# A change to a kernel

A Trainium2 kernel in raw Bass. Each change is traced through the code before it is run; then its result is given, and at the end why.

## The inputs

The reference program's inputs, by name, type and shape:

~~~text
x: float32 [4096, 512]
adj: int32 [4096, 4096]
L0_gnn_Wq: float32 [512, 512]
L0_gnn_bq: float32 [512]
L0_gnn_Wk: float32 [512, 512]
L0_gnn_bk: float32 [512]
L0_gnn_Wv: float32 [512, 512]
L0_gnn_bv: float32 [512]
L0_gnn_Wo: float32 [512, 512]
L0_gnn_bo: float32 [512]
L0_gnn_W1: float32 [2048, 512]
L0_gnn_b1: float32 [2048]
L0_gnn_W2: float32 [512, 2048]
L0_gnn_b2: float32 [512]
L0_gnn_ln1_g: float32 [512]
L0_gnn_ln1_b: float32 [512]
L0_gnn_ln2_g: float32 [512]
L0_gnn_ln2_b: float32 [512]
~~~

## The kernel

This version passes the check below. Parts that the changes do not touch are left out, as marked.

~~~python
import numpy as np
import concourse.bass as bass
from concourse import mybir
from contextlib import ExitStack
F32 = mybir.dt.float32
BF16 = mybir.dt.bfloat16
F16 = mybir.dt.float16
I32 = mybir.dt.int32
U32 = mybir.dt.uint32
ALU = mybir.AluOpType
ACT = mybir.ActivationFunctionType
AX = mybir.AxisListType
P = 128
N = 4096
D = 512
H = 8
DK = D // H
F = 2048
EPS = 1e-5
SCALE = DK ** -0.5
CD = D // P
CF = F // P
T = N // P
# ... lines 24 to 34 stand in the diff
LO = 64
HI = N // LO
REC_K, REC_ADJ, REC_REL, REC = 0, CK, 2 * CK, 3 * CK
REC_TILE = N // CK
def wait_alone(engine, passed, *waits):
# ... lines 40 to 46 stand in the diff
        ps = lambda name, shape: ctx.enter_context(nc.psum_tensor(f"qkv_{name}", shape, F32))
        w = [sb(f"w_{n}", [P, CD, D]) for n in "qkv"]
        bq = sb("bq", [P, CD])
        x = [sb(f"x_{b}", [P, CD, G]) for b in range(2)]
        q = [sb(f"q_{b}", [P, TG, CD, P]) for b in range(2)]
        kv = [sb(f"kv_{b}", [P, TG, 2, D]) for b in range(2)]
# ... lines 53 to 56 left out
        iota = sb("iota", [P, P])
        column = sb("column", [P, 1])
        iota_item = sb("iota_item", [P, IMAX])
# ... lines 60 to 67 left out
        before = sb("before", [P, TG])
# ... lines 69 to 72 left out
        hi = sb("hi", [P, T * B])
        lo = sb("lo", [P, T * B])
        oh_hi = [sb(f"oh_hi_{b}", [P, B, HI], F16) for b in range(2)]
        oh_lo = [sb(f"oh_lo_{b}", [P, B, LO], F16) for b in range(2)]
        oh_n = [sb(f"oh_n_{b}", [P, B, LO], F16) for b in range(2)]
        node = sb("node", [HI, T, LO])
        TQ = T // 4
# ... lines 80 to 88 stand in the diff
        cum = sb("cum", [P, T])
        rnd = sb("rnd", [P, IMAX // NB])
        q_ps = ps("q_ps", [P, 2, G])
        kv_ps = ps("kv_ps", [P, 4, D])
        l_ps = ps("l_ps", [P, 2, 512])
        BASE = 256
# ... lines 95 to 108 left out
        chain = sem("chain")
        placed = sem("placed")
        rec_done, rec_out = sem("rec_done"), sem("rec_out")
        passed = sem("passed")
        block = ctx.enter_context(nc.Block())
        @block.sync
        def _(sp):
            def load(t, half, n):
                src = a["adj_tab"][bass.ds(t * N, N), :].rearrange("(p b) q -> p b q", b=B)
                sp.dma_start(adj[:, n, :, :], src[:, half * HALF:(half + 1) * HALF, :]).then_inc(adj_in[n], 16)
            for n, name in enumerate(("wqT", "wkT", "wvT")):
                sp.dma_start(w[n][:, :, :], a[name].rearrange("(c p) o -> p c o", p=P)).then_inc(w_in, 16)
            sp.dma_start(bq[:, :], a["bq"]).then_inc(w_in, 16)
            for n in range(4):
                load(n // 2, n % 2, n)
            with sp.Fori(1, T // 2) as pair:
                for n in range(4):
                    wait_alone(sp, passed, (red_done, pair * 4 + n - 3))
                    load(pair * 2 + n // 2, n % 2, n)
            for n in range(4):
                sp.wait_ge(rec_done, n + 1)
                sp.dma_start(rec_tab[0:T * REC_TILE, :].rearrange("(t h r) w -> h t (r w)", h=HI, r=LO // CK)[:, n * TQ:(n + 1) * TQ, :],
                             rec[:, :, :, :].rearrange("h t r w -> h t (r w)")).then_inc(rec_out, 16)
            sp.wait_ge(rec_done, 5)
            sp.dma_start(rec_tab[T * REC_TILE:T * REC_TILE + P, :], pad[:, :]).then_inc(rec_out, 16)
            sp.wait_ge(rec_out, 16 * 5)
            for b in range(2):
                sp.wait_ge(q_out[b], 16 * NG // 2)
                sp.wait_ge(kv_out[b], 16 * NG // 2)
        @block.gpsimd
        def _(pool):
# ... lines 140 to 142 left out
            def store(g, b):
                wait_alone(pool, passed, (q_done, (g + 1) * CD))
                pool.dma_start(q_tab[bass.ds(g * G, G), :].rearrange("(t p) f -> p t f", p=P),
                               q[b][:, :, :, :].rearrange("p t c q -> p t (c q)")).then_inc(q_out[b], 16)
                wait_alone(pool, passed, (kv_done, (g + 1) * 2 * TG))
                pool.dma_start(kv_tab[bass.ds(g * G, G), :].rearrange("(t p) f -> p t f", p=P),
                               kv[b][:, :, :, :].rearrange("p t c q -> p t (c q)")).then_inc(kv_out[b], 16)
            def numbers(batch):
                for i in range(TG):
                    wait_alone(pool, passed, (lo_done, batch * TG + i + 1))
# ... lines 153 to 176 left out
        def _(pe):
            pe.wait_ge(w_in, 16 * 4)
            def lists(batch, i):
# ... lines 180 to 184 left out
                for n in range(B):
                    mm = pe.matmul(l_ps[0:HI, b, 0:LO], oh_hi[b][:, n, :], oh_n[b][:, n, :], start=n == 0, stop=n == B - 1)
                mm.then_inc(list_sum, 1)
            def group(g, b):
                first = isinstance(g, int) and g == 0
                pe.wait_ge(x_in[b], g * 8 + 16 - 8 * b)
                for c in range(CD):
                    if not (first and c < 2):
                        pe.wait_ge(q_done, g * CD + c - 1)
                    for i in range(CD):
                        mm = pe.matmul(q_ps[:, c % 2, :], w[0][:, i, c * P:(c + 1) * P], x[b][:, i, :],
                                       start=i == 0, stop=i == CD - 1)
                    mm.then_inc(q_sum, 1)
                for t in range(TG):
                    for n in range(2):
# ... lines 200 to 202 left out
                        for i in range(CD):
                            mm = pe.matmul(kv_ps[:, at % 4, :], x[b][:, i, t * P:(t + 1) * P], w[1 + n][:, i, :],
# ... lines 205 to 253 left out
        def _(dve):
            at = 0
            def link(ins):
                nonlocal at
                at = at + 1
                ins.then_inc(chain, 1)
                dve.wait_ge(chain, at)
# ... lines 261 to 266 left out
            def flags(t, n, seen):
                dve.wait_ge(adj_in[n], seen * 16 + 16)
                dve.tensor_reduce(red[:, n, :], adj[:, n, :, :], AX.X, ALU.max, apply_absolute_value=True).then_inc(red_done, 1)
# ... lines 270 to 272 left out
            def one_hot(batch, i):
# ... lines 274 to 276 left out
                wide = lambda ap: ap[:, bass.ds(t * B, B)].unsqueeze(2).broadcast_to([P, B, LO])
                counted = iota[:, 0:LO].unsqueeze(1).broadcast_to([P, B, LO])
                dve.tensor_tensor(oh_lo[b][:, :, :], wide(lo), counted, ALU.is_equal).then_inc(lo_done, 1)
                dve.tensor_tensor(oh_hi[b][:, :, :], wide(hi), counted, ALU.is_equal).then_inc(hi_done, 1)
            def places(n):
# ... lines 282 to 286 left out
                dve.tensor_reduce(cnt[:, :], marks, AX.X, ALU.add).then_inc(cnt_done, 1)
# ... lines 288 to 296 left out
                dve.tensor_copy(hi[:, bass.ds(n * (TG * B), TG * B)], flat(part_i)).then_inc(chain, 1)
                link(dve.tensor_scalar(place_i[:, :, :], place_i[:, :, :], LO - 1, None, op0=ALU.bitwise_and))
                dve.wait_ge(chain, at + 1)
                dve.tensor_copy(lo[:, bass.ds(n * (TG * B), TG * B)], flat(place_i)).then_inc(placed, 1)
# ... lines 301 to 312 left out
            with dve.Fori(2, NG) as n:
                batch(n)
            at = batch_from + NG * LINKS
            for i in range(TG):
                one_hot(NG - 1, i)
            link(dve.tensor_scalar(gi[:, :], total[:, :], float(KEYS - 1), None, op0=ALU.add))
# ... lines 319 to 327 stand in the diff
            link(dve.tensor_scalar(it_t0, it_nth, float(P), None, op0=ALU.mult))
            link(dve.scalar_tensor_tensor(it_t0, it_tile, float(REC_TILE), it_t0, op0=ALU.mult, op1=ALU.add))
# ... lines 330 to 337 stand in the diff
            link(dve.tensor_scalar(rounds[:, 1:2], gf[:, 0:1], -1.0, None, op0=ALU.add))
            link(dve.memset(pad[:, REC_K:REC_ADJ], 0))
            link(dve.memset(pad[:, REC_ADJ:REC_REL], T * N))
            link(dve.memset(pad[:, REC_REL:REC].bitcast(F32), -1.0))
            for n in range(4):
                last = (n + 1) * TQ
# ... lines 344 to 350 left out
                link(dve.tensor_tensor(r0, slot[:, :].unsqueeze(1).broadcast_to([HI, TQ, LO]), col(total[0:HI, n * TQ:last]), ALU.is_lt))
                link(dve.scalar_tensor_tensor(nd, nd, float(N // 2 + 1), r0, op0=ALU.add, op1=ALU.mult))
                link(dve.tensor_scalar(part(REC_K), r4(nd), -1.0, 0.0, op0=ALU.add, op1=ALU.max))
                link(dve.tensor_scalar(r0, nd, 0.0, None, op0=ALU.is_equal))
                link(dve.tensor_tensor(r0, r0, col(tile_c[:, 1, n * TQ:last]), ALU.mult))
                link(dve.tensor_tensor(r1, nd, col(tile_c[:, 0, n * TQ:last]), ALU.add))
                link(dve.tensor_tensor(part(REC_ADJ), r4(r0), r4(r1), ALU.add))
# ... lines 358 to 364 stand in the diff
        ps = lambda name, shape: ctx.enter_context(nc.psum_tensor(f"att_{name}", shape, F32))
        sem = lambda name: ctx.enter_context(nc.semaphore(f"att_{name}"))
        sems = lambda name: [sem(f"{name}_{b}") for b in range(NB)]
        ident = sb("ident", [P, P])
        iota = sb("iota", [P, P])
        bk = sb("bk", [P, CD])
        index = ring("index", [P, 2], I32)
        index_out = ring("index_out", [P, 1], I32)
        rec = ring("rec", [P, REC], I32)
        kv = ring("kv", [P, CK, 2 * D])
        adj = ring("adj", [P, CK, P], I32)
        qT = ring("qT", [P, CD, P])
        maskT = ring("maskT", [P, CK, P])
# ... lines 378 to 398 stand in the diff
        index_done = sem("index_done")
        out_index = sem("out_index")
        ctx_stored = sem("ctx_stored")
        maskT_done = sem("maskT_done")
        tr_done = sem("tr_done")
        tr_read = sem("tr_read")
        s_done = sem("s_done")
        s_read = sem("s_read")
        stat_done = sem("stat_done")
        alpha_done = sem("alpha_done")
        p_done = sem("p_done")
        pT_done = sem("pT_done")
# ... lines 411 to 423 stand in the diff
                self.i = self.k * NB + self.b
                self.first = isinstance(self.k, int) and self.k == 0
                self.uses = self.k * 16 + 16
            def ahead(self, n):
                return Item(self.k, self.b + n)
        def each_step(engine, step, count):
# ... lines 430 to 435 left out
        def _(sp):
            sp.dma_start(ident[:, :], ident_in).then_inc(const_in, 16)
            sp.dma_start(iota[:, :], iota_in).then_inc(const_in, 16)
            sp.dma_start(bk[:, :], b_k).then_inc(const_in, 16)
        @block.gpsimd
        def _(pool):
            count = pool.value_load(rounds[0:1, 0:1], min_val=2, max_val=ROUNDS)
            last = pool.value_load(rounds[0:1, 1:2], min_val=1, max_val=ROUNDS - 1)
            def gather(out, src, index):
                return pool.indirect_dma_start(out=out, out_offset=None, in_=src,
                                               in_offset=bass.IndirectOffsetOnAxis(ap=index.bitcast(U32), axis=0))
            def load_rec(it):
                if not it.first:
                    wait_alone(pool, passed,
# ... lines 450 to 454 left out
                wait_alone(pool, passed, (index_done, it.i + 1))
                gather(rec[it.b][:, :], rec_tab, index[it.b][:, 0:1]).then_inc(rec_in[it.b], 16)
            def load_adj(it):
                wait_alone(pool, passed, (rec_in[it.b], it.uses))
                for c in range(CK):
# ... lines 460 to 485 stand in the diff
            load(Item(0, 1))
# ... lines 487 to 493 stand in the diff
                    wait_alone(pool, passed, (kv_in[b], (count + 1) * (16 * CK)), (q_in[b], count * 16 + 16))
        @block.tensor
        def _(pe):
            pe.wait_ge(const_in, 48)
            count = pe.value_load(rounds[0:1, 0:1], min_val=2, max_val=ROUNDS)
            def unless_first(it, before, value, semaphore):
                if not (it.first and it.b == 0 and before < 2):
                    pe.wait_ge(semaphore, value)
            def tr(it, n):
                if n == 0:
                    pe.wait_ge(maskT_done, it.i + 1)
                if n == 1:
                    pe.wait_ge(kv_in[it.b], it.uses * CK)
                if n == 0 and not (it.first and it.b == 0):
# ... lines 508 to 555 stand in the diff
            act.wait_ge(const_in, 48)
            count = act.value_load(rounds[0:1, 0:1], min_val=2, max_val=ROUNDS)
# ... lines 558 to 614 stand in the diff
                dve.wait_ge(chain, at)
            def masks(it, at):
                dve.wait_ge(rec_in[it.b], it.uses)
                dve.wait_ge(adj_in[it.b], it.uses * CK)
                if not it.first:
                    dve.wait_ge(tr_done, (it.i - NB) * TR + 1)
                for c in range(CK):
                    dve.scalar_tensor_tensor(maskT[it.b][:, c, :], iota[:, :], rec[it.b][:, REC_REL + c:REC_REL + c + 1].bitcast(F32),
                                             adj[it.b][:, c, :], op0=ALU.is_equal, op1=ALU.add).then_inc(chain, 1)
# ... lines 624 to 682 stand in the diff
def feed_forward(nc, x_rows, ctx_rows, woT, w1T, w2T, b_v, b_o, b_1, b_2, g_1, be_1, g_2, be_2, ident_in, out):
    with ExitStack() as ctx:
        sb = lambda name, shape, dt=F32: ctx.enter_context(nc.sbuf_tensor(f"ff_{name}", shape, dt))
        sem = lambda name: ctx.enter_context(nc.semaphore(f"ff_{name}"))
        ident = sb("ident", [P, P])
        wo = sb("wo", [P, CD, D])
        w1 = sb("w1", [P, CD, F])
        w2 = sb("w2", [P, CF, D])
        b1 = sb("b1", [P, CF])
# ... lines 692 to 698 stand in the diff
        h1T = sb("h1T", [P, CD, G])
        hid = sb("hid", [P, CF, G])
        ob = sb("ob", [P, TG, D])
        bn = sb("bn", [P, TG, 6])
        mv = sb("mv", [P, TG, 2])
# ... lines 704 to 709 left out
        tr_ps = ctx.enter_context(nc.psum_tensor("ff_tr_ps", [P, 2, G], F32))
        row_ps = ctx.enter_context(nc.psum_tensor("ff_row_ps", [P, 4, D], F32))
        hid_ps = ctx.enter_context(nc.psum_tensor("ff_hid_ps", [P, 2, G], F32))
        w_in = sem("w_in")
        cx_in = [sem(f"cx_in_{b}") for b in range(2)]
        x_in = sem("x_in")
        tr_done, tr_read = sem("tr_done"), sem("tr_read")
        row_done, row_read = sem("row_done"), sem("row_read")
        hid_done, hid_read = sem("hid_done"), sem("hid_read")
# ... lines 719 to 724 stand in the diff
        block = ctx.enter_context(nc.Block())
        first = lambda g: isinstance(g, int) and g == 0
        @block.sync
        def _(sp):
            sp.dma_start(ident[:, :], ident_in).then_inc(w_in, 16)
            sp.dma_start(wo[:, :, :], woT.rearrange("(c p) o -> p c o", p=P)).then_inc(w_in, 16)
            for n, v in enumerate((b_o, g_1, be_1, b_2, g_2, be_2)):
                sp.dma_start(vec[:, n, :], v.rearrange("(a o) -> a o", a=1).broadcast_to([P, D])).then_inc(w_in, 16)
            sp.dma_start(b1[:, :], b_1).then_inc(w_in, 16)
            sp.dma_start(bv[:, :], b_v).then_inc(w_in, 16)
# ... lines 735 to 742 stand in the diff
                sp.dma_start(xr[:, :, :], rows(x_rows, g)).then_inc(x_in, 16)
            def store(g):
                wait_alone(sp, passed, (ob_done, (g + 1) * TG))
                sp.dma_start(rows(out, g), ob[:, :, :]).then_inc(stored, 16)
            load(0, 0)
            load_x(0)
            sp.dma_start(w1[:, :, :], w1T.rearrange("(c p) o -> p c o", p=P)).then_inc(w_in, 16)
            sp.dma_start(w2[:, :, :], w2T.rearrange("(c p) o -> p c o", p=P)).then_inc(w_in, 16)
# ... lines 751 to 760 left out
            sp.wait_ge(stored, 16 * NG)
# ... lines 762 to 768 left out
        def _(pe):
            pe.wait_ge(w_in, 16 * 12)
            def tr(at, src, c):
                if not (isinstance(at, int) and at < 2):
                    pe.wait_ge(tr_read, at - 1)
                for t in range(TG):
# ... lines 775 to 783 stand in the diff
                        pe.wait_ge(row_read, row_at(g, 0, t) - 1)
                    for i in range(CD):
                        mm = pe.matmul(row_ps[:, t % 2, :], cxT[:, i, t * P:(t + 1) * P], wo[:, i, :],
                                       start=i == 0, stop=i == CD - 1)
                    mm.then_inc(row_done, 1)
            def hidden(g, b):
# ... lines 790 to 793 left out
                pe.wait_ge(tr_read, (g + 1) * 2 * CD)
                for f in range(CF):
                    pe.wait_ge(hid_read, g * CF + f + 1)
                    for i in range(CD):
                        mm = pe.matmul(hid_ps[:, f % 2, :], w1[:, i, f * P:(f + 1) * P], h1T[:, i, :],
                                       start=i == 0, stop=i == CD - 1)
                    mm.then_inc(hid_done, 1)
            def out_rows(g):
                pe.wait_ge(hid_read, (g + 1) * CF + 2)
                for t in range(TG):
                    pe.wait_ge(row_read, row_at(g, 1, t) - 1)
                    for i in range(CF):
                        mm = pe.matmul(row_ps[:, 2 + t % 2, :], hid[:, i, t * P:(t + 1) * P], w2[:, i, :],
                                       start=i == 0, stop=i == CF - 1)
                    mm.then_inc(row_done, 1)
# ... lines 809 to 821 left out
        def _(act):
# ... lines 823 to 825 left out
            def tr(g, kind, out):
                for c in range(CD):
                    act.wait_ge(tr_done, g * 2 * CD + kind * CD + c + 1)
                    bias = bv[:, c:c + 1] if kind == 0 else zero[:, :]
                    act.activation(out[:, c, :], tr_ps[:, c % 2, :], ACT.Identity, bias=bias).then_inc(tr_read, 1)
            def root(g, kind, t):
                mean_var, rstd = ((mv, rs), (mv2, rs2))[kind]
                act.wait_ge(var_done, row_at(g, kind, t) + 1)
                act.activation(rstd[:, t, :], mean_var[:, t, 1:2], ACT.Sqrt, bias=eps[:, :]).then_inc(root_done, 1)
# ... lines 835 to 845 left out
            def hidden(g):
# ... lines 847 to 852 left out
                for f in range(CF):
                    act.wait_ge(hid_done, g * CF + f + 1)
                    act.activation(hid[:, f, :], hid_ps[:, f % 2, :], ACT.Relu, bias=b1[:, f:f + 1]).then_inc(hid_read, 1)
# ... lines 856 to 867 left out
        def _(dve):
# ... lines 869 to 871 left out
            def norm(at, rows, out, stat, mean_var, rstd, gain, shift, sem_done, root_at):
                def link(ins):
                    nonlocal at
                    at = at + 1
                    ins.then_inc(chain, 1)
                    dve.wait_ge(chain, at)
                at = at + 1
                dve.bn_stats(stat, rows).then_inc(chain, 1)
                wait_alone(dve, passed, (chain, at))
                dve.bn_aggr(mean_var, stat).then_inc(var_done, 1)
                dve.wait_ge(root_done, root_at)
                link(dve.reciprocal(rstd, rstd))
                link(dve.tensor_scalar(rows, rows, mean_var[:, 0:1], rstd, op0=ALU.subtract, op1=ALU.mult))
                link(dve.tensor_tensor(rows, rows, vec[:, gain, :], ALU.mult))
                dve.tensor_tensor(out, rows, vec[:, shift, :], ALU.add).then_inc(sem_done, 1)
            CH1 = 6
            def chain_at(g, kind, t):
# ... lines 889 to 894 stand in the diff
                    dve.tensor_tensor(xr[:, t, :], xr[:, t, :], vec[:, BO, :], ALU.add).then_inc(chain, 1)
                    dve.wait_ge(chain, at + 1)
                    dve.wait_ge(row_done, row_at(g, 0, t) + 1)
                    dve.tensor_tensor(xr[:, t, :], xr[:, t, :], row_ps[:, t % 2, :], ALU.add).then_inc(row_read, 1)
                    dve.wait_ge(row_read, row_at(g, 0, t) + 1)
                    if t == 0 and not (isinstance(g, int) and g < 2):
                        dve.wait_ge(tr_done, (g - 1) * 2 * CD)
                    norm(at + 1, xr[:, t, :], h1[b][:, t, :], bn[:, t, :], mv[:, t, :], rs[:, t, :], G1, BE1, h1_done, row_at(g, 0, t) + 1)
                    dve.wait_ge(h1_done, g * TG + t + 1)
                    dve.sem_inc(chain, 1)
            def out_rows(g, b):
                for t in range(TG):
                    at = chain_at(g, 1, t)
                    dve.tensor_tensor(h1[b][:, t, :], h1[b][:, t, :], vec[:, B2, :], ALU.add).then_inc(chain, 1)
                    dve.wait_ge(chain, at + 1)
                    dve.wait_ge(row_done, row_at(g, 1, t) + 1)
                    dve.tensor_tensor(h1[b][:, t, :], h1[b][:, t, :], row_ps[:, 2 + t % 2, :], ALU.add).then_inc(row_read, 1)
# ... lines 912 to 915 left out
                    dve.sem_inc(chain, 1)
# ... lines 917 to 922 left out
            attn_rows(NG - 1, 1)
            out_rows(NG - 2, 0)
            out_rows(NG - 1, 1)
def layer(nc, a):
    dram = lambda name, shape, dt=F32: nc.dram_tensor(name, shape, dt, kind="Internal").ap()
# ... lines 928 to 939 stand in the diff
    p = np.arange(P)
    t = np.arange(T)
    own = p[:, None] * B // P == t[None, :]
    return {
        "ident": np.eye(P, dtype=np.float32),
        "iota": np.tile(np.arange(P, dtype=np.float32), (P, 1)),
        "iota_item": np.tile(np.arange(IMAX, dtype=np.float32), (P, 1)),
# ... lines 947 to 976 left out
~~~

## The check

Each version is built for the chip and then run in the instruction-level simulator with its race detector on. The run must end, and the outputs must be finite and agree with the reference within bounds. A version can fail by a data race, a semaphore race, a deadlock, NaN or inf, wrong values, a read of memory that it has not written, or a refusal by the build. The simulator fills memory that was never written with NaN and refuses most reads of bytes that still belong to an earlier tile. The race detector takes semaphore waits and drains, with what follows from them, as order. Queue order serves between TensorE's matmuls and transposes, except in the row-tile case below; on another engine it does not order a compute instruction's write after an earlier compute instruction's read, whatever the distance. It also counts as data races, when nothing orders them, two engines on one PSUM bank and 32-partition quadrant, reads included; two matmuls from different row tiles of one tiling mode into one bank and quadrant; and two Pool instructions in which different Q7 cores both read or both write the same 16 partitions, the cores being counted from each operand's start partition. A wait on an engine's compute instruction covers its earlier compute instructions. Most reads of SBUF or PSUM bytes last written under another tensor's name are refused, padding included.

## Change 1, to the kernel above

~~~diff
--- before.py
+++ after.py
@@ -24,11 +24,14 @@
 G = 512
 NG = N // G
 TG = G // P
-CK = 4
+CK = 2
 KEYS = CK * P
 MASKED = -8e9
 RESET = 1e30
-NB = 3
+BANK = 512
+HB = BANK // KEYS
+U = H // HB
+NB = 4
 ROUNDS = (T * (N // KEYS) + NB - 1) // NB
 IMAX = (ROUNDS + 2) * NB
 B = N // P
@@ -40,7 +43,7 @@
     for semaphore, value in waits:
         engine.wait_ge(semaphore, value)
         engine.sem_inc(passed, 1)
-def project_and_list(nc, a, q_tab, kv_tab, rec_tab, it_index, it_merge, rounds):
+def project_and_list(nc, a, q_tab, kv_tab, rec_tab, it_index, it_reset, rounds):
     with ExitStack() as ctx:
         sb = lambda name, shape, dt=F32: ctx.enter_context(nc.sbuf_tensor(f"qkv_{name}", shape, dt))
         sem = lambda name: ctx.enter_context(nc.semaphore(f"qkv_{name}"))
@@ -80,9 +83,10 @@
         rec = sb("rec", [HI, TQ, LO // CK, REC], I32)
         r0, r1 = (found[0:HI, n * TQ * LO:(n + 1) * TQ * LO].rearrange("h (t l) -> h t l", l=LO) for n in range(2))
         adj_flat = adj[:, :, :, :].rearrange("p n b q -> p (n b q)")
-        past = adj_flat.bitcast(BF16)[:, 0:IMAX * T].rearrange("p (i t) -> p i t", t=T)
+        IH = IMAX // 2
+        past = adj_flat.bitcast(BF16)[:, 0:IH * T].rearrange("p (i t) -> p i t", t=T)
         it_tile, it_same, it_nth, it_t0, it_t1 = (
-            adj_flat.bitcast(F32)[:, IMAX * T // 2 + n * IMAX:IMAX * T // 2 + (n + 1) * IMAX] for n in range(5))
+            adj_flat.bitcast(F32)[:, IH * T // 2 + n * IMAX:IH * T // 2 + (n + 1) * IMAX] for n in range(5))
         pad = sb("pad", [P, REC], I32)
         gi = sb("gi", [P, T], I32)
         gf = sb("gf", [P, T])
@@ -319,9 +323,10 @@
             link(dve.tensor_scalar(gi[:, :], gi[:, :], KEYS.bit_length() - 1, None, op0=ALU.arith_shift_right))
             link(dve.tensor_copy(gf[:, :], gi[:, :]))
             link(dve.tensor_tensor_scan(cum[:, :], ones[:, 0:T], gf[:, :], 0.0, op0=ALU.mult, op1=ALU.add))
-            link(dve.tensor_tensor(past, cum[:, :].unsqueeze(1).broadcast_to([P, IMAX, T]),
-                                   iota_item[:, :].unsqueeze(2).broadcast_to([P, IMAX, T]), ALU.is_le))
-            link(dve.tensor_reduce(it_tile, past, AX.X, ALU.add))
+            for n in range(2):
+                link(dve.tensor_tensor(past, cum[:, :].unsqueeze(1).broadcast_to([P, IH, T]),
+                                       iota_item[:, n * IH:(n + 1) * IH].unsqueeze(2).broadcast_to([P, IH, T]), ALU.is_le))
+                link(dve.tensor_reduce(it_tile[:, n * IH:(n + 1) * IH], past, AX.X, ALU.add))
             link(dve.memset(it_same, 0.0))
             link(dve.tensor_tensor(it_same[:, 1:IMAX], it_tile[:, 1:IMAX], it_tile[:, 0:IMAX - 1], ALU.is_equal))
             link(dve.tensor_tensor_scan(it_nth, ones[:, 0:IMAX], it_same, 0.0, op0=ALU.add, op1=ALU.mult))
@@ -330,8 +335,8 @@
             link(dve.tensor_scalar(it_index[:, 0, :], it_t0, float(T * REC_TILE), column[:, 0:1], op0=ALU.min, op1=ALU.add))
             link(dve.tensor_scalar(it_t1, it_tile, float(T - 1), float(P), op0=ALU.min, op1=ALU.mult))
             link(dve.tensor_scalar(it_index[:, 1, :], it_t1, column[:, 0:1], None, op0=ALU.add))
-            link(dve.scalar_tensor_tensor(it_merge[:, 0, :], it_tile, T - 0.5, it_same, op0=ALU.is_gt, op1=ALU.max))
-            link(dve.tensor_scalar(it_merge[:, 1, :], it_merge[:, 0, :], -1.0, RESET, op0=ALU.add, op1=ALU.mult))
+            link(dve.scalar_tensor_tensor(it_t0, it_tile, T - 0.5, it_same, op0=ALU.is_gt, op1=ALU.max))
+            link(dve.tensor_scalar(it_reset[:, :], it_t0, -1.0, RESET, op0=ALU.add, op1=ALU.mult))
             link(dve.tensor_scalar(rnd[:, :], iota_item[:, 0:IMAX:NB], cum[:, T - 1:T], None, op0=ALU.is_lt))
             link(dve.tensor_reduce(gf[:, 0:1], rnd[:, :], AX.X, ALU.add))
             link(dve.tensor_copy(rounds[:, 0:1], gf[:, 0:1]))
@@ -358,7 +363,7 @@
                 link(dve.tensor_tensor(part(REC_REL).bitcast(F32), r4(nd), r4(col(tile_c[:, 2, n * TQ:last])), ALU.add))
                 dve.sem_inc(rec_done, 1)
             dve.sem_inc(rec_done, 1)
-def attend(nc, adj_tab, q_tab, kv_tab, rec_tab, it_index, it_merge, rounds, b_k, ctx_out, ident_in, iota_in):
+def attend(nc, adj_tab, q_tab, kv_tab, rec_tab, it_index, it_reset, rounds, b_k, ctx_out, ident_in, iota_in):
     with ExitStack() as ctx:
         sb = lambda name, shape, dt=F32: ctx.enter_context(nc.sbuf_tensor(f"att_{name}", shape, dt))
         ring = lambda name, shape, dt=F32: [sb(f"{name}_{b}", shape, dt) for b in range(NB)]
@@ -378,21 +383,17 @@
         mask = ring("mask", [P, KEYS])
         kT = ring("kT", [P, CD, KEYS])
         s = ring("s", [P, H, KEYS])
-        pT = sb("pT", [P, 2, CK, P])
+        pT = sb("pT", [P, 2, HB * CK, P])
         gmax = ring("gmax", [P, H])
-        mold = sb("mold", [P, H])
-        mrun = sb("mrun", [P, H])
+        mrun = ring("mrun", [P, H])
         mdiff = ring("mdiff", [P, H])
         negm = ring("negm", [P, H])
         alpha = ring("alpha", [P, H])
         gsum = ring("gsum", [P, H])
-        lrun = sb("lrun", [P, H])
-        rinv = sb("rinv", [P, H])
-        orun = sb("orun", [P, H, DK])
-        cout = ring("cout", [P, D])
-        tr_ps = ps("tr_ps", [P, 2, KEYS])
-        s_ps = ps("s_ps", [P, 2, KEYS])
-        pT_ps = ps("pT_ps", [P, 2, KEYS])
+        orun = ring("orun", [P, H, DK + 1])
+        tr_ps = ps("tr_ps", [P, 2, BANK])
+        s_ps = ps("s_ps", [P, 2, BANK])
+        pT_ps = ps("pT_ps", [P, 2, BANK])
         o_ps = ps("o_ps", [P, 2, D])
         const_in = sem("const_in")
         rec_in, kv_in, adj_in, q_in = sems("rec_in"), sems("kv_in"), sems("adj_in"), sems("q_in")
@@ -411,13 +412,14 @@
         pT_read = sem("pT_read")
         pv_done = sem("pv_done")
         o_done = sem("o_done")
-        c_done = sem("c_done")
         init = sem("init")
         chain = sem("chain")
         passed = sem("passed")
         block = ctx.enter_context(nc.Block())
-        HH = H // 2
-        TR = 1 + CD
+        HH, UH = H // 2, U // 2
+        TR = 1 + CD // HB
+        def heads(u):
+            return [u // 2 * 2 * HB + u % 2 + 2 * j for j in range(HB)]
         class Item:
             def __init__(self, k, b):
                 self.k, self.b = k + b // NB, b % NB
@@ -460,26 +462,26 @@
                     gather(adj[it.b][:, c, :], adj_tab, rec[it.b][:, REC_ADJ + c:REC_ADJ + c + 1]).then_inc(adj_in[it.b], 16)
             def load(it):
                 if not it.first:
-                    wait_alone(pool, passed, (s_done, (it.i - NB + 1) * H))
+                    wait_alone(pool, passed, (s_done, (it.i - NB + 1) * U))
                 gather(qT[it.b][:, :, :].rearrange("p c q -> p (c q)"), q_tab, index[it.b][:, 1:2]).then_inc(q_in[it.b], 16)
                 if not it.first:
-                    wait_alone(pool, passed, (pv_done, (it.i - NB + 1) * H))
+                    wait_alone(pool, passed, (pv_done, (it.i - NB + 1) * U))
                 for c in range(CK):
                     gather(kv[it.b][:, c, :], kv_tab, rec[it.b][:, REC_K + c:REC_K + c + 1]).then_inc(kv_in[it.b], 16)
             def store(it):
                 if not (it.first and it.b == 0):
                     wait_alone(pool, passed, (ctx_stored, it.i * 16))
                 pool.tensor_copy(index_out[it.b][:, :], it_index[:, 1, bass.ds(it.i, 1)]).then_inc(out_index, 1)
-                wait_alone(pool, passed, (out_index, it.i + 1), (c_done, it.i * 2 + 2))
+                wait_alone(pool, passed, (out_index, it.i + 1), (o_done, it.i + 1))
                 pool.indirect_dma_start(out=ctx_out, out_offset=bass.IndirectOffsetOnAxis(ap=index_out[it.b][:, :].bitcast(U32), axis=0),
-                                        in_=cout[it.b][:, :], in_offset=None).then_inc(ctx_stored, 16)
+                                        in_=orun[it.b][:, :, :].rearrange("p h d -> p (h d)"), in_offset=None).then_inc(ctx_stored, 16)
             def step(it):
                 load_rec(it.ahead(3))
                 load(it.ahead(2))
                 load_adj(it.ahead(3))
                 if not (it.first and it.b == 0):
                     store(Item(it.k - 1 if it.b == 0 else it.k, NB - 1 if it.b == 0 else it.b - 1))
-            for b in range(NB):
+            for b in range(3):
                 load_rec(Item(0, b))
                 load_adj(Item(0, b))
             load(Item(0, 0))
@@ -487,7 +489,7 @@
             each_step(pool, step, count)
             store(Item(last, NB - 1))
             wait_alone(pool, passed, (ctx_stored, count * (16 * NB)))
-            for b in range(NB):
+            for b in range(3):
                 wait_alone(pool, passed, (rec_in[b], count * 16 + 16))
                 wait_alone(pool, passed, (adj_in[b], (count + 1) * (16 * CK)))
                 if b < 2:
@@ -508,48 +510,53 @@
                     pe.wait_ge(tr_read, it.i * TR)
                 if n:
                     unless_first(it, n, it.i * TR + n - 1, tr_read)
-                for c in range(CK):
-                    src = maskT[it.b][:, c, :] if n == 0 else kv[it.b][:, c, (n - 1) * P:n * P]
-                    mm = pe.transpose(tr_ps[:, n % 2, c * P:(c + 1) * P], src, ident[:, :])
+                for j in range(1 if n == 0 else HB):
+                    at = ((n - 1) * HB + j) * P
+                    for c in range(CK):
+                        src = maskT[it.b][:, c, :] if n == 0 else kv[it.b][:, c, at:at + P]
+                        mm = pe.transpose(tr_ps[:, n % 2, (j * CK + c) * P:(j * CK + c + 1) * P], src, ident[:, :])
                 mm.then_inc(tr_done, 1)
-            def scores(it, h):
-                if h == 0:
+            def scores(it, u):
+                if u == 0:
                     pe.wait_ge(q_in[it.b], it.uses)
-                if h % 2 == 0:
-                    pe.wait_ge(tr_read, it.i * TR + h // 2 + 2)
-                unless_first(it, h, it.i * H + h - 1, s_read)
-                r = (h % 2) * DK
-                pe.matmul(s_ps[:, h % 2, :], qT[it.b][r:r + DK, h // 2, :], kT[it.b][r:r + DK, h // 2, :],
-                          start=True, stop=True).then_inc(s_done, 1)
-            def probT(it, h):
-                pe.wait_ge(p_done, it.i * H + h + 1)
-                unless_first(it, h, it.i * H + h - 1, pT_read)
-                for c in range(CK):
-                    mm = pe.transpose(pT_ps[:, h % 2, c * P:(c + 1) * P], s[it.b][:, h, c * P:(c + 1) * P], ident[:, :])
+                pe.wait_ge(tr_read, it.i * TR + heads(u)[-1] // 2 // HB + 2)
+                unless_first(it, u, it.i * U + u - 1, s_read)
+                for j, h in enumerate(heads(u)):
+                    rows = slice(h % 2 * DK, h % 2 * DK + DK)
+                    mm = pe.matmul(s_ps[:, u % 2, j * KEYS:(j + 1) * KEYS], qT[it.b][rows, h // 2, :],
+                                   kT[it.b][rows, h // 2, :], start=True, stop=True)
+                mm.then_inc(s_done, 1)
+            def probT(it, u):
+                pe.wait_ge(p_done, it.i * U + u + 1)
+                unless_first(it, u, it.i * U + u - 1, pT_read)
+                for n in range(HB * CK):
+                    h, c = heads(u)[n // CK], n % CK
+                    mm = pe.transpose(pT_ps[:, u % 2, n * P:(n + 1) * P], s[it.b][:, h, c * P:(c + 1) * P], ident[:, :])
                 mm.then_inc(pT_done, 1)
-            def values(it, h):
-                pe.wait_ge(pT_read, it.i * H + h + 1)
-                if h % HH == 0 and not (it.first and it.b == 0):
-                    pe.wait_ge(o_done, it.i * 2 + h // HH - 1)
-                for c in range(CK):
-                    mm = pe.matmul(o_ps[:, h // HH, (h % HH) * DK:(h % HH + 1) * DK], pT[:, h % 2, c, :],
+            def values(it, u):
+                pe.wait_ge(pT_read, it.i * U + u + 1)
+                if u == 0 and not (it.first and it.b < 2):
+                    pe.wait_ge(o_done, it.i - 1)
+                for n in range(HB * CK):
+                    h, c = heads(u)[n // CK], n % CK
+                    mm = pe.matmul(o_ps[:, it.b % 2, h * DK:(h + 1) * DK], pT[:, u % 2, n, :],
                                    kv[it.b][:, c, D + h * DK:D + (h + 1) * DK], start=c == 0, stop=c == CK - 1)
                 mm.then_inc(pv_done, 1)
             def step(it):
                 nxt = it.ahead(1)
-                for n in range(H + 2):
-                    if n < TR:
-                        tr(nxt, n)
-                    if n < H:
+                tr(nxt, 0)
+                for n in range(U + 1):
+                    if n + 1 < TR:
+                        tr(nxt, n + 1)
+                    if n < U:
                         probT(it, n)
-                    if 1 <= n <= H:
+                    if n:
+                        scores(nxt, n - 1)
                         values(it, n - 1)
-                    if n >= 2:
-                        scores(nxt, n - 2)
             for n in range(TR):
                 tr(Item(0, 0), n)
-            for h in range(H):
-                scores(Item(0, 0), h)
+            for u in range(U):
+                scores(Item(0, 0), u)
             each_step(pe, step, count)
         @block.scalar
         def _(act):
@@ -558,57 +565,61 @@
             def tr(it, n):
                 act.wait_ge(tr_done, it.i * TR + n + 1)
                 if n == 0 and not it.first:
-                    act.wait_ge(s_read, (it.i - NB + 1) * H)
+                    act.wait_ge(s_read, (it.i - NB + 1) * U)
                 if n == 1 and not it.first:
-                    act.wait_ge(s_done, (it.i - NB + 1) * H)
-                src = tr_ps[:, n % 2, :]
+                    act.wait_ge(s_done, (it.i - NB + 1) * U)
                 if n == 0:
-                    act.activation(mask[it.b][:, :], src, ACT.Copy).then_inc(tr_read, 1)
-                else:
-                    act.activation(kT[it.b][:, n - 1, :], src, ACT.Identity, bias=bk[:, n - 1:n]).then_inc(tr_read, 1)
+                    act.activation(mask[it.b][:, :], tr_ps[:, 0, 0:KEYS], ACT.Copy).then_inc(tr_read, 1)
+                    return
+                for j in range(HB):
+                    c = (n - 1) * HB + j
+                    ins = act.activation(kT[it.b][:, c, :], tr_ps[:, n % 2, j * KEYS:(j + 1) * KEYS], ACT.Identity, bias=bk[:, c:c + 1])
+                ins.then_inc(tr_read, 1)
             def alphas(it, half):
                 hs = slice(HH * half, HH * half + HH)
                 act.wait_ge(stat_done, it.i * 2 + half + 1)
                 if half == 0 and not it.first:
-                    act.wait_ge(o_done, (it.i - NB + 1) * 2)
+                    act.wait_ge(o_done, it.i - NB + 1)
                 act.activation(alpha[it.b][:, hs], mdiff[it.b][:, hs], ACT.Exp, scale=SCALE).then_inc(alpha_done, 1)
-            def probs(it, h):
-                if h % HH == 0:
-                    alphas(it, h // HH)
-                act.activation(s[it.b][:, h, :], s[it.b][:, h, :], ACT.Exp, bias=negm[it.b][:, h:h + 1], scale=SCALE,
-                               accum_out=gsum[it.b][:, h:h + 1]).then_inc(p_done, 1)
-            def probT(it, h):
-                act.wait_ge(pT_done, it.i * H + h + 1)
-                if not (it.first and it.b == 0 and h < 2):
-                    act.wait_ge(pv_done, it.i * H + h - 1)
-                act.activation(pT[:, h % 2, :, :].rearrange("p c q -> p (c q)"), pT_ps[:, h % 2, :], ACT.Copy)\
+            def probs(it, u):
+                if u % UH == 0:
+                    alphas(it, u // UH)
+                for h in heads(u):
+                    ins = act.activation(s[it.b][:, h, :], s[it.b][:, h, :], ACT.Exp, bias=negm[it.b][:, h:h + 1], scale=SCALE,
+                                         accum_out=gsum[it.b][:, h:h + 1])
+                ins.then_inc(p_done, 1)
+            def probT(it, u):
+                act.wait_ge(pT_done, it.i * U + u + 1)
+                if not (it.first and it.b == 0 and u < 2):
+                    act.wait_ge(pv_done, it.i * U + u - 1)
+                act.activation(pT[:, u % 2, :, :].rearrange("p c q -> p (c q)"), pT_ps[:, u % 2, :], ACT.Copy)\
                    .then_inc(pT_read, 1)
             def step(it):
                 nxt = it.ahead(1)
-                for n in range(H + 2):
-                    if n < TR:
-                        tr(nxt, n)
-                    if n < H:
+                tr(nxt, 0)
+                for n in range(U + 1):
+                    if n + 1 < TR:
+                        tr(nxt, n + 1)
+                    if n < U:
                         probT(it, n)
-                    if n < HH:
-                        probs(it, HH + n)
-                    if n >= 6:
-                        probs(nxt, n - 6)
+                    if n < UH:
+                        probs(it, UH + n)
+                    if n > UH:
+                        probs(nxt, n - UH - 1)
             for n in range(TR):
                 tr(Item(0, 0), n)
-            for h in range(HH):
-                probs(Item(0, 0), h)
+            for u in range(UH):
+                probs(Item(0, 0), u)
             each_step(act, step, count)
         @block.vector
         def _(dve):
-            dve.memset(mrun[:, :], 0.0).then_inc(init, 1)
-            dve.memset(lrun[:, :], 0.0).then_inc(init, 1)
-            dve.memset(orun[:, :, :], 0.0).then_inc(init, 1)
-            dve.wait_ge(init, 3)
+            dve.memset(mrun[NB - 1][:, :], 0.0).then_inc(init, 1)
+            dve.memset(orun[NB - 1][:, :, :], 0.0).then_inc(init, 1)
+            dve.wait_ge(init, 2)
             dve.wait_ge(const_in, 48)
             count = dve.value_load(rounds[0:1, 0:1], min_val=2, max_val=ROUNDS)
-            STAT, MASK, MERGE = 4, CK, 4
-            PER = 2 * STAT + MASK + 2 * MERGE
+            STAT, MASK, MERGE = 3, CK, 1
+            PER = 2 * STAT + MASK + MERGE
             AHEAD = 2 * MASK + 2 * STAT
             def link(ins, at):
                 ins.then_inc(chain, 1)
@@ -624,59 +635,55 @@
                 dve.wait_ge(chain, at + CK)
                 dve.tensor_scalar(maskT[it.b][:, :, :], maskT[it.b][:, :, :], 0.0, MASKED, op0=ALU.is_equal, op1=ALU.mult)\
                    .then_inc(maskT_done, 1)
-            def scores(it, h):
-                if h == 0:
+            def scores(it, u):
+                if u == 0:
                     dve.wait_ge(tr_read, it.i * TR + 1)
                     if not it.first:
-                        dve.wait_ge(pT_done, (it.i - NB + 1) * H)
-                wait_alone(dve, passed, (s_done, it.i * H + h + 1))
-                dve.tensor_tensor_reduce(out=s[it.b][:, h, :], in0=s_ps[:, h % 2, :], in1=mask[it.b][:, :], scale=1.0,
-                                         scalar=-3e38, op0=ALU.add, op1=ALU.max,
-                                         accum_out=gmax[it.b][:, h:h + 1]).then_inc(s_read, 1)
+                        dve.wait_ge(pT_done, (it.i - NB + 1) * U)
+                wait_alone(dve, passed, (s_done, it.i * U + u + 1))
+                for j, h in enumerate(heads(u)):
+                    ins = dve.tensor_tensor_reduce(out=s[it.b][:, h, :], in0=s_ps[:, u % 2, j * KEYS:(j + 1) * KEYS], in1=mask[it.b][:, :],
+                                                   scale=1.0, scalar=-3e38, op0=ALU.add, op1=ALU.max,
+                                                   accum_out=gmax[it.b][:, h:h + 1])
+                ins.then_inc(s_read, 1)
             def stats(it, half, at):
                 hs = slice(HH * half, HH * half + HH)
-                dve.wait_ge(s_read, it.i * H + HH * half + HH)
+                old, new = mrun[(it.b - 1) % NB][:, hs], mrun[it.b][:, hs]
+                reset = it_reset[:, bass.ds(it.i, 1)]
+                dve.wait_ge(s_read, it.i * U + UH * half + UH)
                 if half == 0 and not it.first:
-                    dve.wait_ge(p_done, (it.i - NB + 1) * H)
-                link(dve.tensor_scalar(mold[:, hs], mrun[:, hs], it_merge[:, 0, bass.ds(it.i, 1)],
-                                       it_merge[:, 1, bass.ds(it.i, 1)], op0=ALU.mult, op1=ALU.add), at + 1)
-                link(dve.tensor_tensor(mrun[:, hs], mold[:, hs], gmax[it.b][:, hs], ALU.max), at + 2)
-                link(dve.tensor_tensor(mdiff[it.b][:, hs], mold[:, hs], mrun[:, hs], ALU.subtract), at + 3)
-                link(dve.tensor_scalar(negm[it.b][:, hs], mrun[:, hs], -SCALE, None, op0=ALU.mult), at + 4)
+                    dve.wait_ge(p_done, (it.i - NB + 1) * U)
+                link(dve.scalar_tensor_tensor(new, old, reset, gmax[it.b][:, hs], op0=ALU.add, op1=ALU.max), at + 1)
+                dve.scalar_tensor_tensor(mdiff[it.b][:, hs], old, reset, new, op0=ALU.add, op1=ALU.subtract).then_inc(chain, 1)
+                link(dve.tensor_scalar(negm[it.b][:, hs], new, -SCALE, None, op0=ALU.mult), at + 3)
                 dve.sem_inc(stat_done, 1)
-            def merge(it, half, at):
-                hs = slice(HH * half, HH * half + HH)
-                wide = lambda ap: ap[:, hs].unsqueeze(2).broadcast_to([P, HH, DK])
-                dve.wait_ge(p_done, it.i * H + HH * half + HH)
-                dve.wait_ge(alpha_done, it.i * 2 + half + 1)
-                link(dve.tensor_tensor(lrun[:, hs], lrun[:, hs], alpha[it.b][:, hs], ALU.mult), at + 1)
-                link(dve.tensor_tensor(lrun[:, hs], lrun[:, hs], gsum[it.b][:, hs], ALU.add), at + 2)
-                link(dve.reciprocal(rinv[:, hs], lrun[:, hs]), at + 3)
-                link(dve.tensor_tensor(orun[:, hs, :], orun[:, hs, :], wide(alpha[it.b]), ALU.mult), at + 4)
-                dve.wait_ge(pv_done, it.i * H + HH * half + HH)
-                dve.tensor_tensor(orun[:, hs, :], orun[:, hs, :],
-                                  o_ps[:, half, 0:HH * DK].rearrange("p (h d) -> p h d", d=DK), ALU.add).then_inc(o_done, 1)
-                dve.wait_ge(o_done, it.i * 2 + half + 1)
-                if half == 0 and not it.first:
+            def merge(it, at):
+                old, new = orun[(it.b - 1) % NB], orun[it.b]
+                dve.wait_ge(alpha_done, it.i * 2 + 2)
+                if not it.first:
                     dve.wait_ge(ctx_stored, (it.i - NB + 1) * 16)
-                dve.tensor_tensor(cout[it.b][:, :].rearrange("p (h d) -> p h d", d=DK)[:, hs, :], orun[:, hs, :],
-                                  wide(rinv), ALU.mult).then_inc(c_done, 1)
+                link(dve.tensor_tensor(new[:, :, :], old[:, :, :], alpha[it.b][:, :].unsqueeze(2).broadcast_to([P, H, DK + 1]), ALU.mult), at + 1)
+                dve.wait_ge(p_done, (it.i + 1) * U)
+                dve.tensor_tensor(new[:, :, DK:DK + 1], new[:, :, DK:DK + 1], gsum[it.b][:, :].unsqueeze(2), ALU.add)
+                dve.wait_ge(pv_done, (it.i + 1) * U)
+                dve.tensor_tensor(new[:, :, 0:DK], new[:, :, 0:DK], o_ps[:, it.b % 2, :].rearrange("p (h d) -> p h d", d=DK), ALU.add)\
+                   .then_inc(o_done, 1)
+                dve.wait_ge(o_done, it.i + 1)
             def step(it):
                 nxt, at = it.ahead(1), it.i * PER + AHEAD
-                for n in range(2, H + 2):
-                    scores(nxt, n - 2)
-                    if n == 3:
-                        masks(it.ahead(2), at)
-                    if n == 5:
-                        stats(nxt, 0, at + MASK)
-                    if n == 7:
-                        merge(it, 0, at + MASK + STAT)
-                stats(nxt, 1, at + MASK + STAT + MERGE)
-                merge(it, 1, at + MASK + 2 * STAT + MERGE)
+                scores(nxt, 0)
+                masks(it.ahead(2), at)
+                for u in range(1, UH):
+                    scores(nxt, u)
+                stats(nxt, 0, at + MASK)
+                for u in range(UH, U):
+                    scores(nxt, u)
+                stats(nxt, 1, at + MASK + STAT)
+                merge(it, at + MASK + 2 * STAT)
             masks(Item(0, 0), 0)
             masks(Item(0, 1), MASK)
-            for h in range(H):
-                scores(Item(0, 0), h)
+            for u in range(U):
+                scores(Item(0, 0), u)
             for half in range(2):
                 stats(Item(0, 0), half, 2 * MASK + half * STAT)
             each_step(dve, step, count)
@@ -692,7 +699,9 @@
         bv = sb("bv", [P, CD])
         BO, G1, BE1, B2, G2, BE2 = range(6)
         vec = sb("vec", [P, 6, D])
-        cx = [sb(f"cx_{b}", [P, TG, D]) for b in range(2)]
+        cx = [sb(f"cx_{b}", [P, TG, H, DK + 1]) for b in range(2)]
+        rl = sb("rl", [P, TG, H])
+        cn = sb("cn", [P, TG, D])
         xr = sb("xr", [P, TG, D])
         cxT = sb("cxT", [P, CD, G])
         h1 = [sb(f"h1_{b}", [P, TG, D]) for b in range(2)]
@@ -719,6 +728,7 @@
         h1_done, ob_done = sem("h1_done"), sem("ob_done")
         var_done, root_done = sem("var_done"), sem("root_done")
         chain = sem("chain")
+        rl_done, cn_done = sem("rl_done"), sem("cn_done")
         eps_set = sem("eps_set")
         stored = sem("stored")
         passed = sem("passed")
@@ -735,8 +745,8 @@
             rows = lambda ap, g: ap[bass.ds(g * G, G), :].rearrange("(t p) f -> p t f", p=P)
             def load(g, b):
                 if not (isinstance(g, int) and g < 2):
-                    wait_alone(sp, passed, (tr_done, (g - 2) * 2 * CD + CD))
-                sp.dma_start(cx[b][:, :, :], rows(ctx_rows, g)).then_inc(cx_in[b], 16)
+                    wait_alone(sp, passed, (cn_done, g - 1))
+                sp.dma_start(cx[b][:, :, :, :].rearrange("p t h d -> p t (h d)"), rows(ctx_rows, g)).then_inc(cx_in[b], 16)
             def load_x(g):
                 if not first(g):
                     wait_alone(sp, passed, (h1_done, g * TG))
@@ -775,9 +785,9 @@
                     mm = pe.transpose(tr_ps[:, c % 2, t * P:(t + 1) * P], src[:, t, c * P:(c + 1) * P], ident[:, :])
                 mm.then_inc(tr_done, 1)
             def attn_rows(g, b):
-                pe.wait_ge(cx_in[b], 16 * (g // 2 + 1) if isinstance(g, int) else (g - b) * 8 + 16)
+                pe.wait_ge(cn_done, g + 1)
                 for c in range(CD):
-                    tr(g * 2 * CD + c, cx[b], c)
+                    tr(g * 2 * CD + c, cn, c)
                 pe.wait_ge(tr_read, g * 2 * CD + CD)
                 for t in range(TG):
                     if not (first(g) and t < 2):
@@ -889,6 +899,15 @@
                 base = row_at(g, kind, t)
                 return base * CH1
             def attn_rows(g, b):
+                dve.wait_ge(cx_in[b], g * 8 + 16 - 8 * b)
+                dve.reciprocal(rl[:, :, :], cx[b][:, :, :, DK]).then_inc(rl_done, 1)
+                dve.wait_ge(rl_done, g + 1)
+                if not first(g):
+                    dve.wait_ge(tr_done, (g - 1) * 2 * CD + CD)
+                for t in range(TG):
+                    ins = dve.tensor_tensor(cn[:, t, :].rearrange("p (h d) -> p h d", d=DK), cx[b][:, t, :, 0:DK],
+                                            rl[:, t, :].unsqueeze(2).broadcast_to([P, H, DK]), ALU.mult)
+                ins.then_inc(cn_done, 1)
                 dve.wait_ge(x_in, (g + 1) * 16)
                 for t in range(TG):
                     at = chain_at(g, 0, t)
@@ -928,12 +947,12 @@
     q_tab = dram("q_tab", [N, D])
     kv_tab = dram("kv_tab", [N, 2 * D])
     rec_tab = dram("rec_tab", [T * REC_TILE + P, REC], I32)
-    ctx_rows = dram("ctx_rows", [N, D])
+    ctx_rows = dram("ctx_rows", [N, H * (DK + 1)])
     with (nc.sbuf_tensor("it_index", [P, 2, IMAX], I32) as it_index,
-          nc.sbuf_tensor("it_merge", [P, 2, IMAX], F32) as it_merge,
+          nc.sbuf_tensor("it_reset", [P, IMAX], F32) as it_reset,
           nc.sbuf_tensor("rounds", [P, 2], I32) as rounds):
-        project_and_list(nc, a, q_tab, kv_tab, rec_tab, it_index, it_merge, rounds)
-        attend(nc, a["adj_tab"], q_tab, kv_tab, rec_tab, it_index, it_merge, rounds, a["bk"], ctx_rows, a["ident"], a["iota"])
+        project_and_list(nc, a, q_tab, kv_tab, rec_tab, it_index, it_reset, rounds)
+        attend(nc, a["adj_tab"], q_tab, kv_tab, rec_tab, it_index, it_reset, rounds, a["bk"], ctx_rows, a["ident"], a["iota"])
     feed_forward(nc, a["x"], ctx_rows, a["woT"], a["w1T"], a["w2T"], a["bv"], a["bo"], a["b1"], a["b2"], a["g1"], a["be1"],
                  a["g2"], a["be2"], a["ident"], a["out"])
 def constants():
~~~

### Trace

1. Hunks in order.
 - Constants: CK 4→2, KEYS=256, NB=4, HB=2, U=4, ROUNDS=128, IMAX=520.
 - `it_merge`→`it_reset`; `past` halved over the adj buffer; `it_tile` in two passes.
 - `attend` buffers: `mrun` and `orun` become rings, `orun` gets column DK, `cout`/`lrun` go, PSUM tensors are sized by BANK.
 - `c_done` goes; `heads(u)` and UH=2, TR=3 arrive.
 - Pool waits use U, store sends `orun`; the final waits cover 3 slots.
 - PE, ACT and DVE work per unit of two heads; `o_ps` bank is `it.b % 2`.
 - `feed_forward`: wider `cx`, new `rl`, `cn`, `rl_done`, `cn_done`.
 - `ctx_rows` is [N, 520].

2. Item tables. T*(N//KEYS)=32*16=512, ROUNDS=515//4=128, IMAX=130*4=520, IH=260. `past` takes 260*32*2=16640 bytes; five rows of 520 floats take 10400, starting at float 4160 = byte 16640. The sum is 27040. The adj loads cover 4 slots of HALF*128 words; with HALF=B/2=16 that is 32768 bytes. It fits, and each pass is linked before `past` is overwritten. `rnd` holds 130 and the slice 0:520:4 gives 130. The allocation of `ones`, read as `ones[:, 0:IMAX]`, and the definition of `r4` are left out; nothing printed contradicts them.

3. Reset arithmetic. keep=1 gives 0 and keep=0 gives -1e30. `(old + reset) max gmax` then `(old + reset) - new`: on a reset alpha=exp(-huge)=0, times a finite `orun`, is 0. Item 0 reads `mrun[3]` and `orun[3]`, memset under those names and covered by `dve.wait_ge(init, 2)`. Padding items keep (tile 32 > 31.5) and are masked. No NaN arises.

4. Space in attend. One ring slot: kv 8192, adj 1024, qT 2048, maskT 1024, mask 1024, kT 4096, s 8192, orun 2080, six stat rows 192, indices 36: 27908; times four 111632, far under the limit. PSUM stays 2+2+2+2 banks. In `feed_forward` the printed large tiles reach about 193.6 KB (decimal) of about 212,800 bytes, with only small statistics tiles likely in the omitted lines. In the projection phase growth is some 4 KiB and the total cannot be formed.

5. Row tiles in scores. heads: u0=[0,2], u1=[1,3], u2=[4,6], u3=[5,7]. Could two row tiles meet in one bank? Even u uses rows 0-63 and bank 0, odd u rows 64-127 and bank 1, always. No pair meets. The second `start=True` clears bits, not data, as the Trainium skill's PSUM page says, and neither group accumulates further. kT readiness: u0 and u1 wait item*3+2 (chunks 0,1), u2 and u3 wait item*3+3 (chunks 2,3). Correct.

6. Bank reuse. `scores` waits `s_read` at i*4+u-1, so unit u-2 has been read. `tr`: n=0 waits i*3, n=2 waits i*3+1; TR odd does no harm because n=0 waits for everything. `o_ps` parity equals item parity since NB is even; item 2 waits o_done≥1, which is merge(0). Each head's group of two in `values` finishes before the next `start` in that bank. No engine pair shares a live bank.

7. Chain counts. Prelude: masks 2+2, stats 3+3 = 10 = AHEAD. A step: 2+3+3+1=9=PER. Stats: link to at+1, a bare increment for `mdiff`, link to at+3, which covers it. All increments are DVE's own. They agree.

8. Merge. Is the unlinked `gsum` add a hazard? It reads `new` after the link's wait, writes column 64 only; the next instruction touches columns 0:64, so the bytes are disjoint. `dve.wait_ge(o_done, it.i + 1)` covers both. ACT rewrites `gsum`/`alpha` only after `o_done, it.i - NB + 1`. For item 4: o_done≥1, merge(0) done. Units 0,1 are heads 0-3 and match half 0.

9. The `orun` ring against the store DMA. merge(4) writes `orun[0]` after ctx_stored≥16, the store of item 0. store(i) waits ctx_stored≥16i and o_done≥i+1, so stores of one query tile land in order and the last one holds the full sum. merge(3) overwrites the memset `orun[3]` only after merge(0)'s linked read. `mrun` is protected by the same chain.

10. Ring WAR elsewhere. qT: s_done (i-3)*4; kv: pv_done (i-3)*4; mask: s_read; kT: s_done; s: pT_done; negm/mdiff: p_done; maskT: tr_done (i-4)*3+1. Each names all of item i-4. The waits at 450-454 are left out. `load_rec(Item(0,3))` in step 0 skips them, on a fresh slot. End: records run to item count*4+2 (slots 0-2), kv and q to +1 (slots 0,1), as the final waits drain.

11. Could a cycle form? Step i, PE: tr(i+1,0), tr1, pT0, tr2, pT1, scores0, values0, pT2, scores1, values1, pT3, scores2, values2, scores3, values3. ACT: tr0, tr1, pT0, probs(i,2), tr2, pT1, probs(i,3), pT2, pT3, probs(i+1,0), probs(i+1,1). ACT pT2 needs values0, after scores0, whose `s_read` came from DVE's previous step. PE pT2 needs probs(i,2), already issued by ACT before it. PE scores2 needs DVE scores0, reached after merge(i-1). PE's tr0 needs masks(i+1), made in step i-1; probs(i+1,0) needs scores 0,1 only. DVE merge(i) ends on values3 and an old store. Pool's store(i-1) needs merge(i-1), from the step before. The last step runs the same with item count*4 as nxt. No cycle.

12. Feed forward. `cx_in` wait: g=0→16, g=1→16, g=2→32, g=7→64; right per slot. `cn` is written after tr_done (g-1)*8+4 and read after cn_done g+1. Is `rl` overwritten while group g-1 still reads it? The later `dve.wait_ge(chain, at + 1)` in attn_rows(g-1) covers those reads. SP reloads `cx[b]` at cn_done g-1, so groups to g-2 are consumed, reciprocal included. PE's transposes now wait for DVE: does DVE's out_rows(g-2) need PE work behind that wait? Both sides count rows by the shared `row_at`, and PE's attn_rows holds transposes and rows together, so PE's out_rows(g-2) precedes attn_rows(g). The PE loop itself is left out; the printed counts exclude a cycle.

13. Layout and operands. 8*65=520 columns on both sides of `ctx_rows`; `rl` is the reciprocal of column 64, a positive sum, and bv is added after normalising. Each DVE instruction has at most one PSUM input, and all SBUF inputs start at partition 0.

14. Weighing: no fault found. The riskiest new access is merge's write into `orun[it.b]`, read by the store DMA, closed by `dve.wait_ge(ctx_stored, (it.i - NB + 1) * 16)`. What remains is the omitted lines: the size of `ones`, `r4` and the record waits. The forecast is a pass.

Verdict before the run: it passes the check (chance of passing: 84 in 100).

### Result

The version passed the check.

## Why change 1 passed

A near version failed with a data race:

~~~text
PsumBankConflict: PSUM bank conflict (core 0): PE WRITE(att_s_ps) and the earlier PE WRITE(att_s_ps) both use PSUM bank 2, partitions 0-31, and nothing orders them: the earlier instruction is PE instruction #1435 and engine PE is only synchronized with PE instructions through #1430. PSUM collision: two Tensor Engine matmuls from different row tiles (stationary operands at SBUF partitions 0 and 64, tiling mode 64x128) write the same PSUM bank quadrant (partitions 0-127 and 0-127) without ordering. The PE array runs different row tiles of one tiling mode concurrently; on trn2 this is NRT error 1004 (PSUM_COLLISION) at 4 or more fp32 columns per matmul and silently wrong sums at 1-2 columns.
[cut]
~~~

From that version to this one (the hunks that bear on the fault; 4 others are left out):

~~~diff
--- before.py
+++ after.py
@@ -419,4 +419,6 @@
         HH, UH = H // 2, U // 2
         TR = 1 + CD // HB
+        def heads(u):
+            return [u // 2 * 2 * HB + u % 2 + 2 * j for j in range(HB)]
         class Item:
             def __init__(self, k, b):
@@ -518,8 +520,7 @@
                 if u == 0:
                     pe.wait_ge(q_in[it.b], it.uses)
-                pe.wait_ge(tr_read, it.i * TR + (u * HB // 2 // HB) + 2)
+                pe.wait_ge(tr_read, it.i * TR + heads(u)[-1] // 2 // HB + 2)
                 unless_first(it, u, it.i * U + u - 1, s_read)
-                for j in range(HB):
-                    h = u * HB + j
+                for j, h in enumerate(heads(u)):
                     rows = slice(h % 2 * DK, h % 2 * DK + DK)
                     mm = pe.matmul(s_ps[:, u % 2, j * KEYS:(j + 1) * KEYS], qT[it.b][rows, h // 2, :],
~~~

The easiest place to break was `scores` on PE. One unit puts HB = 2 matmuls into one bank, `s_ps[:, u % 2, ...]`, and the row tile of each follows head parity: `rows = slice(h % 2 * DK, h % 2 * DK + DK)`.

The near version took `h = u * HB + j`. Unit 0 was heads 0 and 1, rows 0-63 and 64-127, written into one bank with no wait between them. Its message names that pair: two PE writes to `att_s_ps`, bank 2, stationary operands at partitions 0 and 64, with the earlier instruction #1435 and PE synchronized only through #1430.

This version takes `u // 2 * 2 * HB + u % 2 + 2 * j`: units [0,2], [1,3], [4,6], [5,7]. Even units use rows 0-63 and `s_ps` index 0, odd units rows 64-127 and index 1. With U = 4 that holds across items, so each bank sees one row tile. The `tr_read` wait follows `heads(u)[-1]`, so kT chunks 0 and 1, then 2 and 3, are ready.

The deciding rule is that different row tiles of one tiling mode may not write one bank and quadrant unordered. The message and the Trainium skill's PSUM page both state it. In the kernel before the change `s_ps[:, h % 2, :]` held one head per bank, by the same parity as the rows.

The trace in hindsight. The forecast was right, and step 5 decided it, finding the unit pairs and one row tile per bank.

One false step, harmless: step 10, "Each names all of item i-4". The `maskT` wait, `(it.i - NB) * TR + 1`, names only the first of that item's three `tr_done` counts, which covers the mask transposes, its only printed reader on another engine.

Step 12 says "the printed counts exclude a cycle" while PE's group loop is left out, so that was inferred. Steps 2 and 10 also lean on left-out lines (HALF, the record waits). For the simulator the pass settles these, with `ones` and `r4`. A chip run is not run.

To carry over. When several heads are packed into one PSUM bank and each head's operand rows depend on its parity, list for every unit the start partition of each matmul beside its bank, and check that unordered matmuls in a bank share one row tile.
